# Pool-engine ordering of the square sums against the low halves in the mixer's main loop, and early evaluation of sync-engine counts and offsets

A Trainium2 kernel in raw Bass, reviewed for correctness before it was run.

## The reference

~~~python
import numpy as np
import jax
import jax.numpy as jnp
def _softmax(x, axis=-1):
    return jax.nn.softmax(x, axis=axis)
def _gelu(x):
    return jax.nn.gelu(x, approximate=True)
def _silu(x):
    return jax.nn.silu(x)
def _sigmoid(x):
    return jax.nn.sigmoid(x)
def _layernorm(x, axis=-1, eps=1e-05):
    m = jnp.mean(x, axis=axis, keepdims=True)
    v = jnp.var(x, axis=axis, keepdims=True)
    return (x - m) / jnp.sqrt(v + eps)
def _scatter_add(tgt, idx, src, axis=0):
    return tgt.at[idx].add(src)
def _segment_sum(src, seg, n):
    return jax.ops.segment_sum(src, seg, n)
kernel_name = 'mk_adaln_d1_jaxref_r4_671407'
def setup_inputs(seed: int=0):
    np.random.seed(seed)
    _w = jnp.asarray
    def _L0_attn_setup():
        import jax, jax.numpy as jnp
        import numpy as np
        EPS = 1.1920929e-07
        def _rms(x):
            return x * jax.lax.rsqrt(jnp.mean(x * x, axis=-1, keepdims=True) + EPS)
        key = jax.random.key(seed)
        k0, k1, k2, k3 = jax.random.split(key, 4)
        B, S, D, DFF = (4, 512, 512, 2048)
        x = jax.random.normal(k0, (B, S, D), dtype=jnp.float32)
        w_qkv = jax.random.normal(k1, (3 * D, D), dtype=jnp.float32) * 0.02
        w_swiglu = jax.random.normal(k2, (2 * DFF, D), dtype=jnp.float32) * 0.02
        w_out = jax.random.normal(k3, (D, DFF), dtype=jnp.float32) * 0.02
        return {'x': x, 'w_qkv': w_qkv, 'w_swiglu': w_swiglu, 'w_out': w_out}
    _L0_attn_in = _L0_attn_setup()
    def _L0_ffn_setup():
        import jax, jax.numpy as jnp
        import numpy as np
        _FP4_LUT = jnp.array([0.0, 0.5, 1.0, 1.5, 2.0, 3.0, 4.0, 6.0, -0.0, -0.5, -1.0, -1.5, -2.0, -3.0, -4.0, -6.0], dtype=jnp.float32)
        GROUP_SIZE = 128
        EPS = 1e-06
        def _dequant_fp4(packed_i32, scales_f16, group_size):
            out_f, in_p = packed_i32.shape
            w = packed_i32.astype(jnp.uint32)
            shifts = jnp.arange(8, dtype=jnp.uint32) * 4
            nib = w[:, :, None] >> shifts & jnp.uint32(15)
            vals = _FP4_LUT[nib.astype(jnp.int32)].reshape(out_f, in_p * 8)
            s = scales_f16.astype(jnp.float32).T
            s_full = jnp.repeat(s, group_size, axis=1)
            return vals * s_full
        key = jax.random.key(seed)
        k1, k2, k3, k4, k5 = jax.random.split(key, 5)
        B, S, H, I = (4, 512, 512, 1408)
        x = jax.random.normal(k1, (B, S, H), dtype=jnp.float32)
        gate_up_packed = jax.random.randint(k2, (2 * I, H // 8), 0, 2147483647, dtype=jnp.int32)
        gate_up_scales = jax.random.uniform(k3, (H // GROUP_SIZE, 2 * I), dtype=jnp.float32).astype(jnp.float16)
        down_packed = jax.random.randint(k4, (H, I // 8), 0, 2147483647, dtype=jnp.int32)
        down_scales = jax.random.uniform(k5, (I // GROUP_SIZE, H), dtype=jnp.float32).astype(jnp.float16)
        return {'x': x, 'gate_up_packed': gate_up_packed, 'gate_up_scales': gate_up_scales, 'down_packed': down_packed, 'down_scales': down_scales}
    _L0_ffn_in = _L0_ffn_setup()
    _L0_c = _w((lambda *s: np.random.randn(*s).astype(np.float32) * 0.05)(1, 512))
    _L0_wmod = _w((lambda *s: np.random.randn(*s).astype(np.float32) * 0.05)(512, 6 * 512) * 512 ** (-0.5))
    _d = {'L0_attn_x': _L0_attn_in['x'], 'L0_attn_w_qkv': _L0_attn_in['w_qkv'], 'L0_attn_w_swiglu': _L0_attn_in['w_swiglu'], 'L0_attn_w_out': _L0_attn_in['w_out'], 'L0_ffn_gate_up_packed': _L0_ffn_in['gate_up_packed'], 'L0_ffn_gate_up_scales': _L0_ffn_in['gate_up_scales'], 'L0_ffn_down_packed': _L0_ffn_in['down_packed'], 'L0_ffn_down_scales': _L0_ffn_in['down_scales'], 'L0_c': _L0_c, 'L0_wmod': _L0_wmod}
    _x0 = _d['L0_attn_x']
    _d['L0_attn_x'] = jax.random.normal(jax.random.fold_in(jax.random.key(seed), 1), (1, 4096, 512), dtype=_x0.dtype)
    del _x0
    return _d
def reference(L0_attn_x, L0_attn_w_qkv, L0_attn_w_swiglu, L0_attn_w_out, L0_ffn_gate_up_packed, L0_ffn_gate_up_scales, L0_ffn_down_packed, L0_ffn_down_scales, L0_c, L0_wmod):
    def _L0_attn_ref(x, w_qkv, w_swiglu, w_out):
        import jax, jax.numpy as jnp
        import numpy as np
        EPS = 1.1920929e-07
        def _rms(x):
            return x * jax.lax.rsqrt(jnp.mean(x * x, axis=-1, keepdims=True) + EPS)
        qkv = _rms(x) @ w_qkv.T
        q, k, v = jnp.split(qkv, 3, axis=-1)
        q = _rms(q)
        k = _rms(k)
        w = jnp.exp(k)
        kv_cum = jnp.cumsum(w * v, axis=1)
        w_cum = jnp.cumsum(w, axis=1)
        y = jax.nn.sigmoid(q) * (kv_cum / (w_cum + 1e-06))
        uv = y @ w_swiglu.T
        u, g = jnp.split(uv, 2, axis=-1)
        return x + u * jax.nn.silu(g) @ w_out.T
    def _L0_ffn_ref(x, gate_up_packed, gate_up_scales, down_packed, down_scales):
        import jax, jax.numpy as jnp
        import numpy as np
        _FP4_LUT = jnp.array([0.0, 0.5, 1.0, 1.5, 2.0, 3.0, 4.0, 6.0, -0.0, -0.5, -1.0, -1.5, -2.0, -3.0, -4.0, -6.0], dtype=jnp.float32)
        GROUP_SIZE = 128
        EPS = 1e-06
        def _dequant_fp4(packed_i32, scales_f16, group_size):
            out_f, in_p = packed_i32.shape
            w = packed_i32.astype(jnp.uint32)
            shifts = jnp.arange(8, dtype=jnp.uint32) * 4
            nib = w[:, :, None] >> shifts & jnp.uint32(15)
            vals = _FP4_LUT[nib.astype(jnp.int32)].reshape(out_f, in_p * 8)
            s = scales_f16.astype(jnp.float32).T
            s_full = jnp.repeat(s, group_size, axis=1)
            return vals * s_full
        I = gate_up_packed.shape[0] // 2
        w_gu = _dequant_fp4(gate_up_packed, gate_up_scales, GROUP_SIZE)
        w_down = _dequant_fp4(down_packed, down_scales, GROUP_SIZE)
        gate_up = jnp.einsum('bsh,oh->bso', x, w_gu)
        gate, up = (gate_up[..., :I], gate_up[..., I:])
        h = jax.nn.silu(gate) * up
        y = jnp.einsum('bsi,hi->bsh', h, w_down)
        rms = jnp.sqrt(jnp.mean(y * y, axis=-1, keepdims=True) + EPS)
        return y / rms
    x = L0_attn_x
    mod = (_silu(L0_c) @ L0_wmod).reshape(L0_c.shape[0], 6, 1, -1)
    sa, ca, ga, sb, cb, gb = (mod[:, 0], mod[:, 1], mod[:, 2], mod[:, 3], mod[:, 4], mod[:, 5])
    ga = (2 * (ga >= 0) - 1) * jnp.maximum(jnp.abs(ga), 0.25)
    gb = (2 * (gb >= 0) - 1) * jnp.maximum(jnp.abs(gb), 0.25)
    h = _layernorm(x, axis=-1) * (1 + ca) + sa
    x = x + ga * _L0_attn_ref(h, L0_attn_w_qkv, L0_attn_w_swiglu, L0_attn_w_out)
    h = _layernorm(x, axis=-1) * (1 + cb) + sb
    x = x + gb * _L0_ffn_ref(h, L0_ffn_gate_up_packed, L0_ffn_gate_up_scales, L0_ffn_down_packed, L0_ffn_down_scales)
    return x
_drawn_inputs = setup_inputs
def setup_inputs(seed=0):
    import zlib
    import numpy as np
    out = dict(_drawn_inputs(seed))
    spreads = {}
    factors = {'L0_attn_w_qkv': 8.0, 'L0_attn_w_swiglu': 8.0, 'L0_attn_w_out': 8.0}
    for name, (base, spread) in spreads.items():
        noise = np.random.default_rng([zlib.crc32(name.encode()), seed]).standard_normal(out[name].shape)
        drawn = base * np.exp(spread * noise) if base else spread * noise
        out[name] = jnp.asarray(drawn.astype(out[name].dtype))
    for name, factor in factors.items():
        out[name] = (out[name] * factor).astype(out[name].dtype)
    return out
~~~

## The kernel before

This version deadlocked:

~~~text
DeadlockException: Deadlock detected!
simulate(): machine quiescent with 19 timeline(s) still parked — deadlock:
  core 0 I-103: parked on SemWait { wait: SyncWait { sync_type: semaphore, id: 158, ant_name: Some("a_decoded"), wait_mode: sem_ge_imm, wait_value: Some(2), wait_reg: None }, receive_overhead_ns: 0 }
  core 0 I-1104: parked on SemWait { wait: SyncWait { sync_type: semaphore, id: 120, ant_name: Some("a_sq_sum"), wait_mode: sem_ge_imm, wait_value: Some(27), wait_reg: None }, receive_overhead_ns: 12 }
  core 0 I-4184: parked on SemWait { wait: SyncWait { sync_type: semaphore, id: 120, ant_name: Some("a_sq_sum"), wait_mode: sem_ge_imm, wait_value: Some(25), wait_reg: None }, receive_overhead_ns: 8 }
  core 0 I-4186: parked on DeviceAcquire { device: Engine { engine: Activation, component: WAIT_STAGE }, role: OTHER, parts: DeviceParts { mask: 65535, mode: 0 } }
  core 0 I-5070: parked on SemWait { wait: SyncWait { sync_type: semaphore, id: 167, ant_name: Some("a_UG_high"), wait_mode: sem_ge_imm, wait_value: Some(5), wait_reg: None }, receive_overhead_ns: 35 }
  core 0 I-5072: parked on DeviceAcquire { device: Engine { engine: Pool, component: WAIT_STAGE }, role: OTHER, parts: DeviceParts { mask: 65535, mode: 0 } }
  core 0 I-5758: parked on SemWait { wait: SyncWait { sync_type: semaphore, id: 165, ant_name: Some("a_g_silu"), wait_mode: sem_ge_imm, wait_value: Some(6), wait_reg: None }, receive_overhead_ns: 7 }
[cut]
~~~

Parts that the change does not touch are left out, as marked.

~~~python
from contextlib import ExitStack
import concourse.bass as bass
from concourse import mybir
ALU = mybir.AluOpType
ACT = mybir.ActivationFunctionType
F32 = mybir.dt.float32
F16 = mybir.dt.float16
BF16 = mybir.dt.bfloat16
I32 = mybir.dt.int32
P = 128
def program(nc, xT, wqkvT, wswT, woutT, packed, gu_scales, down_scales, c_col, wmod, outT):
    D, S = xT.shape
    T = 512
    NB = S // T
    DT = D // P
    FT = woutT.shape[0] // P
    I_T = gu_scales.shape[1] // 2
    GU = DT * 2 * I_T * P
    QKV = 3 * DT
    DOWN = I_T * D
    LN_EPS, RMS_EPS, CUM_EPS, FFN_EPS = 1e-5, 1.1920929e-07, 1e-6, 1e-6
    xT_t = xT.rearrange("(c p) s -> p c s", p=P)
    outT_t = outT.rearrange("(c p) s -> p c s", p=P)
    h_dram = nc.dram_tensor("h_scratch", [D, S], F32, kind="Internal").ap()
    x1_dram = nc.dram_tensor("x1_scratch", [D, S], F32, kind="Internal").ap()
    h_t = h_dram.rearrange("(c p) s -> p c s", p=P)
    x1_t = x1_dram.rearrange("(c p) s -> p c s", p=P)
    gu_dram = nc.dram_tensor("gu_scratch", [P, GU], BF16, kind="Internal").ap()
    down_hi_dram = nc.dram_tensor("down_hi_scratch", [P, DOWN], F16, kind="Internal").ap()
    down_lo_dram = nc.dram_tensor("down_lo_scratch", [P, DOWN], BF16, kind="Internal").ap()
    whole = ExitStack()
    with whole:
        def sem(name):
            return whole.enter_context(nc.semaphore(name))
        def keep(name, shape, dt):
            return whole.enter_context(nc.sbuf_tensor(name, shape, dt))
        mod = keep("mod", [P, 24], F32)
        ones = keep("ones", [P, P], F32)
        eps = keep("eps", [P, 3], F32)
        bank = [whole.enter_context(nc.psum_tensor(f"bank{i}", [P, T], F32)) for i in range(8)]
        SA, CA, GA, SB, CB, GB = (slice(DT * i, DT * i + DT) for i in range(6))
        mixer(nc, locals())
        ffn(nc, locals())
def counts(eng, *values):
    return [n if isinstance(n, int) else eng.snap(eng.to_reg(n)) for n in values]
def mixer(nc, v):
    P_, T, NB, DT, FT, QKV, S = P, v["T"], v["NB"], v["DT"], v["FT"], v["QKV"], v["S"]
    mod, ones, eps, bank = v["mod"], v["ones"], v["eps"], v["bank"]
    SA, CA, GA = v["SA"], v["CA"], v["GA"]
    GB = v["GB"]
    xT_t, h_t, x1_t = v["xT_t"], v["h_t"], v["x1_t"]
    GU, DOWN = v["GU"], v["DOWN"]
    CUM_EPS = v["CUM_EPS"]
    GU_CHUNKS, DOWN_CHUNKS = 4, 2
    CHUNKS = GU_CHUNKS + DOWN_CHUNKS
    CH = GU // (NB * GU_CHUNKS)
    assert CH * NB * GU_CHUNKS == GU and CH * NB * DOWN_CHUNKS == DOWN
    with ExitStack() as ctx:
        def sb(name, shape, dt):
            return ctx.enter_context(nc.sbuf_tensor(name, shape, dt))
        def sem(name):
            return v["sem"]("a_" + name)
        wqkv = sb("wqkv", [P, 2, DT, QKV * P], F16)
        wsw = sb("wsw", [P, 2, DT, 2 * FT * P], F16)
        wout = sb("wout", [P, 2, FT, DT * P], F16)
        X = sb("X", [P, DT, T], F32)
        H = sb("H", [P, 2, DT, T], F16)
        K = sb("K", [P, DT, T], F32)
        V = sb("V", [P, DT, T], F32)
        Q = sb("Q", [P, DT, T], F32)
        Y = sb("Y", [P, 2, DT, T], F16)
        SQ = sb("SQ", [P, 2, T], F32)
        RS = sb("RS", [P, T], F32)
        RD = sb("RD", [P, 2, T], F32)
        late = sb("late", [P, 4 * T], F32)
        UG = late[:, 0:2 * T].bitcast(F16).rearrange("p (b h t) -> p b h t", b=2, h=2)
        G = late[:, 2 * T:3 * T]
        XR = late[:, 3 * T:4 * T]
        HR = sb("HR", [P, T], F32)
        run = sb("run", [P, T], BF16)
        carry = sb("carry", [P, 2, DT], F32)
        cc = sb("cc", [P, 2, DT], F32)
        gtmp = sb("gtmp", [P, 3, 2 * DT], F32)
        U_BANK, G_BANK, R_BANK, O_BANK = bank[0], bank[1], bank[2:4], bank[4:8]
        MEAN, VAR, HSQ, KSQ, QSQ = range(5)
        SLOT = [0, 1, 0, 1, 0]
        WAVE = {VAR: 0, HSQ: 1, KSQ: 2, QSQ: 3}
        word = sb("word", [P, 2, CH], I32)
        row = sb("row", [P, 2, CH], F16)
        low3 = sb("low3", [P, CH], I32)
        bit3 = sb("bit3", [P, CH], I32)
        t1 = sb("t1", [P, CH], F32)
        t2 = sb("t2", [P, CH], F32)
        val = sb("val", [P, CH], BF16)
        val_hi = sb("val_hi", [P, CH], F16)
        lane = sb("lane", [P, 1], I32)
        shift = sb("shift", [P, 1], I32)
# ... lines 98 to 144 left out
        decoded = sem("decoded")
        part_stored = sem("part_stored")
        y_ready = sem("y_ready")
        Y_high = sem("Y_high")
        Y_low = sem("Y_low")
        u_done = sem("u_done")
        g_done = sem("g_done")
        g_silu = sem("g_silu")
        ug_ready = sem("ug_ready")
        UG_high = sem("UG_high")
        UG_low = sem("UG_low")
        out_used = sem("out_used")
        res_loaded = sem("res_loaded")
        res_sum = sem("res_sum")
        x1_ready = sem("x1_ready")
        x1_stored = sem("x1_stored")
        def tok(b):
            return bass.ds(b * T, T)
        wq_src = v["wqkvT"].rearrange("(c p) n -> p c n", p=P)
        ws_src = v["wswT"].rearrange("(c p) n -> p c n", p=P)
        wo_src = v["woutT"].rearrange("(c p) n -> p c n", p=P)
        pieces = [(wqkv[:, :, :, n * T:(n + 1) * T], wq_src[:, :, n * T:(n + 1) * T]) for n in range(QKV * P // T)]
        pieces += [(wsw[:, :, :, n * T:(n + 1) * T], ws_src[:, :, n * T:(n + 1) * T]) for n in range(2 * FT * P // T)]
        pieces += [(wout[:, :, n * DT:(n + 1) * DT, :], wo_src[:, n * DT:(n + 1) * DT, :]) for n in range(FT // DT)]
        NQ = QKV * P // T
        STAGES = [K[:], V[:], Q[:], Y[:].rearrange("p a c t -> p (a c t)").bitcast(F32).rearrange("p (c t) -> p c t", t=T),
                  late[:].rearrange("p (c t) -> p c t", t=T)]
        def stage_of(n):
            return n if n < NQ else NQ + (n - NQ) % 2
        def stage_uses(n):
            return sum(1 for m in range(n + 1) if stage_of(m) == stage_of(n))
        wmod_t = v["wmod"].rearrange("(k p) n -> p k n", p=P)
        wmod_sb = [wsw[:, 1, :, :].rearrange("p c n -> p (c n)").bitcast(F32),
                   wout[:].rearrange("p h c n -> p (h c n)").bitcast(F32)]
        HALF = 3 * DT * P
        assert DT * HALF <= DT * FT * P
        n_wout = len(pieces) - FT // DT
        block = ctx.enter_context(nc.Block())
        @block.sync
        def _(sp):
            def load_x(b):
                if not (isinstance(b, int) and b == 0):
                    sp.wait_ge(H_low, DT * b)
                sp.dma_start(X[:], xT_t[:, :, tok(b)]).then_inc(x_loaded, 16)
            def store_h(b):
                sp.wait_ge(h_ready, DT * (b + 1))
                sp.dma_start(h_t[:, :, tok(b)], X[:]).then_inc(h_stored, 16)
            def residual(b):
                stored, = counts(sp, 16 * (b + 1))
                sp.wait_ge(h_stored, stored)
                for c in range(DT):
                    free, ready = counts(sp, 16 * (DT * b + c), DT * b + c + 1)
                    sp.wait_ge(x1_stored, free)
                    sp.dma_start(XR, xT_t[:, c, tok(b)]).then_inc(res_loaded, 16)
                    sp.dma_start(HR[:], h_t[:, c, tok(b)]).then_inc(res_loaded, 16)
                    sp.wait_ge(x1_ready, ready)
                    sp.dma_start(x1_t[:, c, tok(b)], XR).then_inc(x1_stored, 16)
            def load_words(b, k):
                at = (GU_CHUNKS * b + k) * CH if k < GU_CHUNKS else GU + (DOWN_CHUNKS * b + k - GU_CHUNKS) * CH
                if k >= 2:
                    sp.wait_ge(words_used, CHUNKS * b + k - 1)
                elif not (isinstance(b, int) and b == 0):
                    sp.wait_ge(words_used, CHUNKS * b)
                sp.dma_start(word[:, k % 2, :], v["packed"][:, bass.ds(at, CH)]).then_inc(words_loaded[k % 2], 16)
                if k >= GU_CHUNKS:
                    if not (isinstance(b, int) and b == 0):
                        sp.wait_ge(decoded, CHUNKS * b)
                    sp.dma_start(row[:, k - GU_CHUNKS, :],
                                 v["down_scales"][:, bass.ds((DOWN_CHUNKS * b + k - GU_CHUNKS) * CH, CH)].to_broadcast([P, CH])
                                 ).then_inc(rows_loaded, 16)
            def store_values(b, k):
                sp.wait_ge(decoded, CHUNKS * b + k + 1)
                if k < GU_CHUNKS:
                    sp.dma_start(v["gu_dram"][:, bass.ds((GU_CHUNKS * b + k) * CH, CH)], val[:]).then_inc(part_stored, 16)
                else:
                    at = bass.ds((DOWN_CHUNKS * b + k - GU_CHUNKS) * CH, CH)
                    sp.dma_start(v["down_hi_dram"][:, at], val_hi[:]).then_inc(part_stored, 16)
                    sp.dma_start(v["down_lo_dram"][:, at], val[:]).then_inc(part_stored, 16)
            def load_piece(n):
                if n >= NQ + 2:
                    sp.wait_ge(w_low, n - 1)
                if n == n_wout:
                    sp.wait_ge(mod_summed, 2)
                sp.dma_start(STAGES[stage_of(n)], pieces[n][1]).then_inc(w_loaded[stage_of(n)], 16)
            def load_wmod(half):
                for k in range(DT):
                    sp.dma_start(wmod_sb[half][:, k * HALF:(k + 1) * HALF],
                                 wmod_t[:, k, half * HALF:(half + 1) * HALF]).then_inc(wmod_loaded, 16)
            sp.dma_start(cc[:, 0, :], v["c_col"]).then_inc(c_loaded, 16)
            load_x(0)
            load_wmod(0)
            for n in range(NQ + 2):
                load_piece(n)
            store_h(0)
            load_x(1)
            load_wmod(1)
            for n in range(NQ + 2, n_wout):
                load_piece(n)
            load_piece(n_wout)
            store_h(1)
            for n in range(n_wout + 1, len(pieces)):
                load_piece(n)
            def iteration(b, s1):
                load_words(b, 0)
                load_words(b, 1)
                if s1:
                    load_x(b + 2)
                store_values(b, 0)
                load_words(b, 2)
                store_values(b, 1)
                load_words(b, 3)
                if s1:
                    store_h(b + 2)
                for k in range(2, CHUNKS):
                    store_values(b, k)
                    if k + 2 < CHUNKS:
                        load_words(b, k + 2)
                residual(b)
            iteration(0, True)
            with sp.Fori(1, NB - 2) as b:
                iteration(b, True)
# ... lines 266 to 268 left out
            sp.wait_ge(x1_stored, 16 * DT * NB)
            sp.wait_ge(part_stored, 16 * (CHUNKS + DOWN_CHUNKS) * NB)
        @block.tensor
        def _(pe):
            def reduce(kind, b):
                slot = SLOT[kind]
                if kind == MEAN:
                    pe.wait_ge(tile_sum, 3 * (b + 1))
                else:
                    pe.wait_ge(sq_sum, 3 * (4 * b + WAVE[kind] + 1))
                if kind in (HSQ,):
                    pe.wait_ge(centred, DT * (b + 1))
                elif kind == QSQ:
                    pe.wait_ge(root, 4 * b + 2)
                elif kind == KSQ:
                    pe.wait_ge(root, 4 * b + 1)
                elif not (isinstance(b, int) and b == 0):
                    pe.wait_ge(root, 4 * b)
                nc.tensor.matmul(R_BANK[slot][:], ones[:], RS[:], start=True, stop=True).then_inc(reduced, 1)
            def three_pass(out, w, x, kt, last_kt, first=0):
                for k in range(kt):
                    for pw, px in ((0, 0), (1, 0), (0, 1)):
                        mm = nc.tensor.matmul(out, w(pw, k), x(px, k), start=(k == 0 and pw == 0 and px == 0),
                                              stop=(k == kt - 1 and px == 1))
                return mm
            def qkv(b):
                pe.wait_ge(H_high, DT * (b + 1))
                pe.wait_ge(H_low, DT * (b + 1))
                n = 0
                for part in (1, 0, 2):
                    for c in range(DT):
                        out = bank[n % 2]
                        col = (part * DT + c) * P
                        if n >= 2:
                            pe.wait_ge(qkv_out, QKV * b + n - 1)
                        elif not (isinstance(b, int) and b == 0):
                            if not (isinstance(b, int) and b == 1):
                                pe.wait_ge((ug_ready, g_silu)[n], FT * (b - 1))
                            pe.wait_ge(qkv_out, QKV * b)
# ... lines 308 to 313 left out
            def output(b, j):
                pe.wait_ge(UG_high, FT * b + j + 1)
                pe.wait_ge(UG_low, FT * b + j + 1)
                if j == 0 and not (isinstance(b, int) and b == 0):
                    pe.wait_ge(res_sum, DT * b)
                for c in range(DT):
# ... lines 320 to 322 left out
                mm.then_inc(out_used, 1)
            def swiglu(b, s2, s1):
                pe.wait_ge(Y_high, DT * (b + 1))
                pe.wait_ge(Y_low, DT * (b + 1))
                for j in range(FT):
                    for which, out, done, read in ((1, G_BANK, g_done, g_silu), (0, U_BANK, u_done, ug_ready)):
                        if j == 0:
                            if not (isinstance(b, int) and b == 0):
                                pe.wait_ge(read, FT * b)
                            pe.wait_ge(qkv_out, QKV * (b + 2 if s2 else b + 1))
                        else:
                            pe.wait_ge(read, FT * b + j)
                        col = (which * FT + j) * P
                        three_pass(out[:], lambda pw, k: wsw[:, pw, k, col:col + P],
                                   lambda px, k: Y[:, px, k, :], DT, 0).then_inc(done, 1)
                    if s1 and j in (1, 5, 10):
                        reduce({1: MEAN, 5: VAR, 10: HSQ}[j], b + 2)
                    if j:
                        output(b, j - 1)
                output(b, FT - 1)
            def iteration(b, s2, s1):
                if s2:
                    qkv(b + 1)
                swiglu(b, s2, s1)
            pe.wait_ge(const_ready, 1)
            pe.wait_ge(c_silu, 1)
# ... lines 349 to 357 left out
            modulation(0)
            reduce(VAR, 0)
            reduce(HSQ, 0)
            pe.wait_ge(w_low, NQ)
            pe.wait_ge(w_high, NQ)
            qkv(0)
            modulation(1)
            for kind in (MEAN, VAR, HSQ):
                reduce(kind, 1)
            pe.wait_ge(w_low, len(pieces))
# ... lines 368 to 374 left out
        def _(act):
            def square(kind, b, src, ready, per, c0=0):
                use = 4 * b + WAVE[kind]
                for c in range(DT):
                    act.wait_ge(ready, per * b + c0 + c + 1)
                    if c >= 2:
                        act.wait_ge(sq_sum, 3 * use + 1)
                    elif not (isinstance(b, int) and b == 0 and kind == VAR):
                        act.wait_ge(sq_sum, 3 * use - 1 + c)
                    nc.scalar.activation(SQ[:, c % 2, :], src[:, c, :], ACT.Square).then_inc(squared, 1)
            def sqrt(kind, b):
                slot = SLOT[kind]
                use = 4 * b + WAVE[kind]
                act.wait_ge(reduced, 5 * b + kind + 1)
                if kind == VAR:
                    if not (isinstance(b, int) and b == 0):
                        act.wait_ge(k_norm, DT * b)
                elif kind == HSQ:
                    if not (isinstance(b, int) and b == 0):
                        act.wait_ge(q_norm, DT * b)
                elif kind == KSQ:
                    act.wait_ge(scaled, DT * (b + 1))
                else:
                    act.wait_ge(hn_ready, DT * (b + 1))
                nc.scalar.activation(RD[:, slot, :], R_BANK[slot][:], ACT.Sqrt,
                                     bias=eps[:, (0 if kind == VAR else 1):(1 if kind == VAR else 2)]).then_inc(root, 1)
            def s1_var(b):
                square(VAR, b, X, centred, DT)
            def s1_h(b):
                square(HSQ, b, X, h_ready, DT)
            def s1_split(b):
                for c in range(DT):
                    act.wait_ge(hn_ready, DT * b + c + 1)
                    if c == 0 and not (isinstance(b, int) and b == 0):
                        act.wait_ge(qkv_done, QKV * b)
                    nc.scalar.activation(H[:, 0, c, :], X[:, c, :], ACT.Copy).then_inc(H_high, 1)
# ... lines 411 to 413 left out
            def s2_copies(b):
                if isinstance(b, int) and b == 0:
                    act.wait_ge(w_low, NQ)
                else:
                    act.wait_ge(Y_low, DT * b)
                    act.wait_ge(Y_high, DT * b)
# ... lines 420 to 438 left out
            def s2_split(b):
                if not (isinstance(b, int) and b == 0):
                    act.wait_ge(u_done, FT * b)
                else:
                    act.wait_ge(w_low, len(pieces))
                for c in range(DT):
                    act.wait_ge(y_ready, DT * b + c + 1)
                    nc.scalar.activation(Y[:, 0, c, :], V[:, c, :], ACT.Copy).then_inc(Y_high, 1)
            def silu(b, j):
                act.wait_ge(g_done, FT * b + j + 1)
                if not (isinstance(b, int) and b == 0 and j == 0):
                    act.wait_ge(UG_low, FT * b + j)
                nc.scalar.activation(G, G_BANK[:], ACT.Silu).then_inc(g_silu, 1)
            def high(b, j):
                act.wait_ge(ug_ready, FT * b + j + 1)
                if j >= 2:
                    act.wait_ge(out_used, FT * b + j - 1)
                elif not (isinstance(b, int) and b == 0):
                    act.wait_ge(out_used, FT * b)
                nc.scalar.activation(UG[:, j % 2, 0, :], G, ACT.Copy).then_inc(UG_high, 1)
            def iteration(b, s2, s1):
                if s2:
                    s2_copies(b + 1)
                    sqrt(KSQ, b + 1)
                    sqrt(QSQ, b + 1)
                for j in range(FT):
# ... lines 465 to 467 left out
                    if s2 and j == 3:
                        s2_exp_q(b + 1)
                    if s1 and j == 4:
                        s1_var(b + 2)
                    if s1 and j == 6:
                        sqrt(VAR, b + 2)
                    if s1 and j == 9:
                        s1_h(b + 2)
                    if s1 and j == 11:
                        sqrt(HSQ, b + 2)
                    high(b, j)
                    if s1 and j == 14:
                        s1_split(b + 2)
                if s2:
# ... lines 482 to 489 left out
            split(0)
            sqrt(VAR, 0)
            split(1)
            s1_h(0)
            split(2)
            sqrt(HSQ, 0)
            s1_split(0)
            s2_copies(0)
            sqrt(KSQ, 0)
            sqrt(QSQ, 0)
            s2_exp(0)
            s1_var(1)
            s2_exp_q(0)
            sqrt(VAR, 1)
            s1_h(1)
            sqrt(HSQ, 1)
            s1_split(1)
            s2_split(0)
            iteration(0, True, True)
            with act.Fori(1, NB - 2) as b:
                iteration(b, True, True)
            iteration(NB - 2, True, False)
            iteration(NB - 1, False, False)
        @block.gpsimd
        def _(pool):
            def add_squares(kind, b):
                use = 4 * b + WAVE[kind]
                pool.wait_ge(reduced, 5 * b + kind)
                pool.wait_ge(squared, DT * use + 2)
                nc.gpsimd.tensor_tensor(RS[:], SQ[:, 0, :], SQ[:, 1, :], ALU.add).then_inc(sq_sum, 1)
                for c in range(2, DT):
                    pool.wait_ge(squared, DT * use + c + 1)
                    pool.wait_ge(sq_sum, 3 * use + c - 1)
                    nc.gpsimd.tensor_tensor(RS[:], RS[:], SQ[:, c % 2, :], ALU.add).then_inc(sq_sum, 1)
            def add_x(b):
                pool.wait_ge(x_loaded, 16 * (b + 1))
                if not (isinstance(b, int) and b == 0):
                    pool.wait_ge(reduced, 5 * b)
                nc.gpsimd.tensor_tensor(RS[:], X[:, 0, :], X[:, 1, :], ALU.add).then_inc(tile_sum, 1)
                for c in range(2, DT):
                    pool.wait_ge(tile_sum, 3 * b + c - 1)
                    nc.gpsimd.tensor_tensor(RS[:], RS[:], X[:, c, :], ALU.add).then_inc(tile_sum, 1)
            def weigh(b):
                for c in range(DT):
                    pool.wait_ge(k_exp, DT * b + c + 1)
                    pool.wait_ge(qkv_out, QKV * (b + 1))
                    nc.gpsimd.tensor_tensor(V[:, c, :], K[:, c, :], V[:, c, :], ALU.mult).then_inc(wv_ready, 1)
            def low(b, j):
                pool.wait_ge(UG_high, FT * b + j + 1)
                nc.gpsimd.tensor_tensor(UG[:, j % 2, 1, :], G, UG[:, j % 2, 0, :], ALU.subtract).then_inc(UG_low, 1)
            def iteration(b, s2, s1):
                if s2:
                    add_squares(KSQ, b + 1)
                    add_squares(QSQ, b + 1)
                for j in range(FT):
                    low(b, j)
                    if s1 and j == 0:
                        add_x(b + 2)
                    if s2 and j == 2:
                        weigh(b + 1)
                    if s1 and j == 4:
                        add_squares(VAR, b + 2)
                    if s1 and j == 9:
                        add_squares(HSQ, b + 2)
            def split(n):
                pool.wait_ge(w_loaded[stage_of(n)], 16 * stage_uses(n))
                if n == NQ:
                    pool.wait_ge(mod_summed, 1)
                nc.gpsimd.tensor_copy(pieces[n][0][:, 0], STAGES[stage_of(n)]).then_inc(w_high_pool, 1)
            nc.gpsimd.iota(lane[:], pattern=[[0, 1]], base=0, channel_multiplier=1).then_inc(lane_ready, 1)
            add_x(0)
            add_squares(VAR, 0)
            add_squares(HSQ, 0)
            for n in range(NQ, NQ + 3):
                split(n)
            add_squares(KSQ, 0)
            split(NQ + 3)
            split(NQ + 4)
            add_squares(QSQ, 0)
            split(NQ + 5)
            add_x(1)
            split(NQ + 6)
            weigh(0)
            split(NQ + 7)
            add_squares(VAR, 1)
            split(NQ + 8)
            add_squares(HSQ, 1)
            for n in range(NQ + 9, len(pieces)):
                split(n)
            iteration(0, True, True)
            with pool.Fori(1, NB - 2) as b:
                iteration(b, True, True)
            iteration(NB - 2, True, False)
            iteration(NB - 1, False, False)
        @block.vector
        def _(dve):
            def inverse(kind, b):
                n = 4 * b + WAVE[kind] + 1
                dve.wait_ge(root, n)
                nc.vector.reciprocal(RD[:, SLOT[kind], :], RD[:, SLOT[kind], :]).then_inc(recip, 1)
                dve.wait_ge(recip, n)
            def times(dst, a, b_, done):
                nc.vector.tensor_tensor(dst, a, b_, ALU.mult).then_inc(done, 1)
            def s1_centre(b):
                dve.wait_ge(reduced, 5 * b + MEAN + 1)
                for c in range(DT):
                    nc.vector.tensor_tensor(X[:, c, :], X[:, c, :], R_BANK[SLOT[MEAN]][:], ALU.subtract).then_inc(centred, 1)
            def s1_modulate(b):
                dve.wait_ge(squared, DT * (4 * b + WAVE[VAR] + 1))
                for c in range(DT):
                    times(X[:, c, :], X[:, c, :], RD[:, SLOT[VAR], :], scaled)
                for c in range(DT):
                    dve.wait_ge(scaled, DT * b + c + 1)
                    nc.vector.tensor_scalar(X[:, c, :], X[:, c, :], mod[:, CA][:, c:c + 1], mod[:, SA][:, c:c + 1],
                                            ALU.mult, ALU.add).then_inc(h_ready, 1)
            def s1_norm(b):
                dve.wait_ge(h_stored, 16 * (b + 1))
                dve.wait_ge(squared, DT * (4 * b + WAVE[HSQ] + 1))
                for c in range(DT):
                    times(X[:, c, :], X[:, c, :], RD[:, SLOT[HSQ], :], hn_ready)
            def s1_low(b):
                for c in range(DT):
# ... lines 612 to 616 left out
            def s2_norm_q(b):
                for c in range(DT):
                    times(Q[:, c, :], Q[:, c, :], RD[:, SLOT[QSQ], :], q_norm)
            def scan(b, buf, which, ready, done, copied):
                for c in range(DT):
                    dve.wait_ge(ready, DT * b + c + 1)
                    dve.wait_ge(wv_ready, DT * b + c + 1)
                    if not (isinstance(b, int) and b == 0):
                        dve.wait_ge(copied, DT * b)
                    first = isinstance(b, int) and b == 0
                    nc.vector.tensor_tensor_scan(buf[:, c, :], run[:], buf[:, c, :],
                                                 0.0 if first else carry[:, which, c:c + 1],
                                                 ALU.mult, ALU.add).then_inc(done, 1)
            def keep_last(b, buf, which, done, copied):
# ... lines 631 to 667 left out
            def decode_chunk(b, k):
# ... lines 669 to 682 left out
                dve.wait_ge(decode[3], n)
                stored = (CHUNKS + DOWN_CHUNKS) * b + k + max(k - GU_CHUNKS, 0)
                if not (isinstance(stored, int) and stored == 0):
                    dve.wait_ge(part_stored, 16 * stored)
                if k < GU_CHUNKS:
                    nc.vector.tensor_tensor(val[:], t1[:], t2[:], ALU.mult).then_inc(decoded, 1)
                else:
                    m = DOWN_CHUNKS * b + k - GU_CHUNKS + 1
                    nc.vector.tensor_tensor(t1[:], t1[:], t2[:], ALU.mult).then_inc(decode[4], 1)
                    dve.wait_ge(decode[4], 2 * m - 1)
                    dve.wait_ge(rows_loaded, 16 * m)
                    nc.vector.tensor_tensor(t1[:], t1[:], row[:, k - GU_CHUNKS, :], ALU.mult).then_inc(decode[4], 1)
                    dve.wait_ge(decode[4], 2 * m)
                    nc.vector.tensor_copy(val_hi[:], t1[:]).then_inc(decode[5], 1)
                    dve.wait_ge(decode[5], m)
                    nc.vector.tensor_tensor(val[:], t1[:], val_hi[:], ALU.subtract).then_inc(decoded, 1)
                dve.wait_ge(decoded, n)
            def iteration(b, s2, s1):
                if s2:
                    inverse(KSQ, b + 1)
                for j in range(FT):
                    hidden(b, j)
                    if s2:
# ... lines 706 to 722 left out
                        if j == 13:
                            s2_y(n)
                    if s1:
                        n = b + 2
                        if j == 2:
                            s1_centre(n)
                        if j == 7:
                            inverse(VAR, n)
                        if j == 8:
                            s1_modulate(n)
                        if j == 12:
                            inverse(HSQ, n)
                        if j == 13:
                            s1_norm(n)
# ... lines 737 to 743 left out
            def split(n):
                if n < NQ:
                    dve.wait_ge(w_high, n + 1)
                else:
                    dve.wait_ge(w_high_pool, n - NQ + 1)
                nc.vector.tensor_tensor(pieces[n][0][:, 1], STAGES[stage_of(n)], pieces[n][0][:, 0],
# ... lines 750 to 780 left out
            split(0)
            inverse(VAR, 0)
            s1_modulate(0)
            split(1)
            split(2)
            inverse(HSQ, 0)
            s1_norm(0)
            s1_low(0)
# ... lines 789 to 802 left out
            split(NQ + 7)
            inverse(VAR, 1)
            s1_modulate(1)
            s2_denominator(0)
            split(NQ + 8)
            s2_invert(0, 0)
            s2_invert(0, 1)
            inverse(HSQ, 1)
            s1_norm(1)
            for n in range(NQ + 9, len(pieces)):
# ... lines 813 to 823 left out
def ffn(nc, v):
    T, NB, DT, I_T, GU, D = v["T"], v["NB"], v["DT"], v["I_T"], v["GU"], v["D"]
    mod, ones, eps, bank = v["mod"], v["ones"], v["eps"], v["bank"]
    SB, CB, GB = v["SB"], v["CB"], v["GB"]
    x1_t, outT_t = v["x1_t"], v["outT_t"]
    NSUM = DT - 1
    with ExitStack() as ctx:
        def sb(name, shape, dt):
            return ctx.enter_context(nc.sbuf_tensor("f_" + name, shape, dt))
        def sem(name):
            return v["sem"]("f_" + name)
        DOWN = v["DOWN"]
        gu_16 = sb("gu_16", [P, 2 * I_T, DT], F16)
        gu_s = sb("gu_s", [P, 2 * I_T, DT], F32)
        down_hi = sb("down_hi", [P, DOWN], F16)
        down_lo = sb("down_lo", [P, DOWN], BF16)
        values = sb("values", [P, GU], BF16)
        N = sb("N", [P, DT, T], F32)
        H = sb("H", [P, 2, 2, DT, T], F16)
        SQ = sb("SQ", [P, 2, T], F32)
        SQY = sb("SQY", [P, 2, T], F32)
        RS = sb("RS", [P, T], F32)
        RSY = sb("RSY", [P, T], F32)
        RV = sb("RV", [P, T], F32)
        RY = sb("RY", [P, T], F32)
        A = sb("A", [P, 3, 4, T], F32)
        HH = sb("HH", [P, 3, 2, T], F16)
        Y = sb("Y", [P, DT, T], F32)
        X = sb("X", [P, DT, T], F32)
        EV = bank[0:3]
        R = bank[3]
        O = bank[4:8]
        def slot(j):
            return 2 if j == I_T - 1 else j % 2
        GROUPS = 2 * DT
        EV_BANK = [m % 3 for m in range(GROUPS)]
        def before(m):
            if m >= 3:
                return 0, m - 3
            return 1, max(k for k in range(GROUPS) if EV_BANK[k] == EV_BANK[m])
        gu_loaded, down_loaded = sem("gu_loaded"), sem("down_loaded")
        scales_loaded, scales_ready = sem("scales_loaded"), sem("scales_ready")
# ... lines 866 to 874 left out
        def tok(b):
            return bass.ds(b * T, T)
        def first(b):
            return isinstance(b, int) and b == 0
        def blocks(eng, iteration):
            iteration(0, 0, False, True)
            iteration(1, 1, True, True)
            iteration(2, 0, True, True)
            with eng.Fori(3, NB - 2, 2) as b:
                iteration(b, 1, True, True)
                iteration(b + 1, 0, True, True)
            iteration(NB - 1, 1, True, False)
        def slot_free(eng, done, b, j):
            if j < 2:
                if not first(b):
                    eng.wait_ge(done, I_T * b - 2 + j)
            elif j == I_T - 1:
                if not first(b):
                    eng.wait_ge(done, I_T * b)
            else:
                eng.wait_ge(done, I_T * b + j - 1)
        @block.sync
        def _(sp):
            sp.dma_start(gu_16[:], v["gu_scales"]).then_inc(scales_loaded, 16)
            sp.dma_start(N[:], x1_t[:, :, tok(0)]).then_inc(n_loaded, 16)
            sp.dma_start(values[:], v["gu_dram"]).then_inc(gu_loaded, 16)
            sp.dma_start(down_hi[:], v["down_hi_dram"]).then_inc(down_loaded, 16)
            sp.dma_start(down_lo[:], v["down_lo_dram"]).then_inc(down_loaded, 16)
# ... lines 903 to 918 left out
        def _(pe):
            def bank_free(means, variances, ys):
                for s, n in ((centred, means * DT), (var_root, variances), (y_root, ys)):
                    if not (isinstance(n, int) and n <= 0):
                        pe.wait_ge(s, n)
            def mean(b):
# ... lines 925 to 985 left out
        def _(act):
            def squares(b, ring, src, ready, done, sums):
                for c in range(DT):
                    act.wait_ge(ready, DT * b + c + 1)
                    if c >= 2:
                        act.wait_ge(sums, NSUM * b + 1)
# ... lines 992 to 1197 left out
def kernel(L0_attn_x, L0_attn_w_qkv, L0_attn_w_swiglu, L0_attn_w_out, L0_ffn_gate_up_packed,
# ... lines 1199 to 1219 left out
    args = [nc.dram_tensor(name, a.shape, mybir.dt.from_np(a.dtype), kind="ExternalInput").ap() for name, a in arrays.items()]
    D, S = arrays["xT"].shape
    outT = nc.dram_tensor("outT", (D, S), F32, kind="ExternalOutput").ap()
# ... lines 1223 to 1226 left out
~~~

## The change

In each mixer iteration the Pool engine now sums the variance and RMS squares of block b+2 before it forms the low half of hidden tile 4 or 9. This matches the Activation queue, which issues those squares before the matching high half. On the sync engine, wait counts and DRAM byte offsets that depend on the loop variable are evaluated ahead of the waits that precede their use. `counts` now calls `compute_val` and hands the expressions back, in place of snapping registers.

~~~diff
--- before.py
+++ after.py
@@ -41,9 +41,12 @@
         SA, CA, GA, SB, CB, GB = (slice(DT * i, DT * i + DT) for i in range(6))
         mixer(nc, locals())
         ffn(nc, locals())
 def counts(eng, *values):
-    return [n if isinstance(n, int) else eng.snap(eng.to_reg(n)) for n in values]
+    for n in values:
+        if not isinstance(n, int):
+            eng.compute_val(n)
+    return values
 def mixer(nc, v):
     P_, T, NB, DT, FT, QKV, S = P, v["T"], v["NB"], v["DT"], v["FT"], v["QKV"], v["S"]
     mod, ones, eps, bank = v["mod"], v["ones"], v["eps"], v["bank"]
     SA, CA, GA = v["SA"], v["CA"], v["GA"]
@@ -189,19 +192,22 @@
             def store_h(b):
                 sp.wait_ge(h_ready, DT * (b + 1))
                 sp.dma_start(h_t[:, :, tok(b)], X[:]).then_inc(h_stored, 16)
             def residual(b):
-                stored, = counts(sp, 16 * (b + 1))
+                stored, free, ready = counts(sp, 16 * (b + 1), 16 * DT * b, DT * b + 1)
                 sp.wait_ge(h_stored, stored)
                 for c in range(DT):
-                    free, ready = counts(sp, 16 * (DT * b + c), DT * b + c + 1)
+                    if c:
+                        free, ready = counts(sp, 16 * (DT * b + c), DT * b + c + 1)
                     sp.wait_ge(x1_stored, free)
                     sp.dma_start(XR, xT_t[:, c, tok(b)]).then_inc(res_loaded, 16)
                     sp.dma_start(HR[:], h_t[:, c, tok(b)]).then_inc(res_loaded, 16)
                     sp.wait_ge(x1_ready, ready)
                     sp.dma_start(x1_t[:, c, tok(b)], XR).then_inc(x1_stored, 16)
             def load_words(b, k):
                 at = (GU_CHUNKS * b + k) * CH if k < GU_CHUNKS else GU + (DOWN_CHUNKS * b + k - GU_CHUNKS) * CH
+                if k >= GU_CHUNKS:
+                    counts(sp, (DOWN_CHUNKS * b + k - GU_CHUNKS) * CH * 2)
                 if k >= 2:
                     sp.wait_ge(words_used, CHUNKS * b + k - 1)
                 elif not (isinstance(b, int) and b == 0):
                     sp.wait_ge(words_used, CHUNKS * b)
@@ -212,13 +218,15 @@
                     sp.dma_start(row[:, k - GU_CHUNKS, :],
                                  v["down_scales"][:, bass.ds((DOWN_CHUNKS * b + k - GU_CHUNKS) * CH, CH)].to_broadcast([P, CH])
                                  ).then_inc(rows_loaded, 16)
             def store_values(b, k):
+                at = (GU_CHUNKS * b + k) * CH if k < GU_CHUNKS else (DOWN_CHUNKS * b + k - GU_CHUNKS) * CH
+                counts(sp, at * 2)
                 sp.wait_ge(decoded, CHUNKS * b + k + 1)
+                at = bass.ds(at, CH)
                 if k < GU_CHUNKS:
-                    sp.dma_start(v["gu_dram"][:, bass.ds((GU_CHUNKS * b + k) * CH, CH)], val[:]).then_inc(part_stored, 16)
+                    sp.dma_start(v["gu_dram"][:, at], val[:]).then_inc(part_stored, 16)
                 else:
-                    at = bass.ds((DOWN_CHUNKS * b + k - GU_CHUNKS) * CH, CH)
                     sp.dma_start(v["down_hi_dram"][:, at], val_hi[:]).then_inc(part_stored, 16)
                     sp.dma_start(v["down_lo_dram"][:, at], val[:]).then_inc(part_stored, 16)
             def load_piece(n):
                 if n >= NQ + 2:
@@ -541,17 +549,17 @@
                 if s2:
                     add_squares(KSQ, b + 1)
                     add_squares(QSQ, b + 1)
                 for j in range(FT):
+                    if s1 and j == 4:
+                        add_squares(VAR, b + 2)
+                    if s1 and j == 9:
+                        add_squares(HSQ, b + 2)
                     low(b, j)
                     if s1 and j == 0:
                         add_x(b + 2)
                     if s2 and j == 2:
                         weigh(b + 1)
-                    if s1 and j == 4:
-                        add_squares(VAR, b + 2)
-                    if s1 and j == 9:
-                        add_squares(HSQ, b + 2)
             def split(n):
                 pool.wait_ge(w_loaded[stage_of(n)], 16 * stage_uses(n))
                 if n == NQ:
                     pool.wait_ge(mod_summed, 1)
~~~

## The check

The check is the build for the chip, then a run in the instruction-level simulator with its race detector on. The run must end, and the outputs must be finite and agree with the reference within bounds. The ways it can end:

A. it passes
B. a data race: two accesses to the same memory (SBUF, PSUM or DRAM) that nothing orders, a PSUM bank conflict among them
C. a semaphore race: a wait that different increments can meet, or an increment or clear that is not ordered with a wait and can change what the wait sees
D. deadlock or hang: instructions wait on each other for ever, whether the build finds the cycle, the simulator stops, or the run times out
E. NaN or inf turns up in an output or on the way
F. wrong values: finite, but they differ from the reference by more than the check allows
G. a read of memory that was never written or still holds another tile's data, or an access out of bounds
H. the build refuses the kernel: no space, an operand or instruction that the hardware rules do not allow, or a check of the builder such as low-precision accumulation
I. the chip stops the program with an error

## The review, before the run

**The old cycle.** At b=0, j=4, ACT runs `s1_var(2)` before `high(0, 4)`. VAR of block 2 is use 8, so squares c=2 and c=3 wait `sq_sum >= 25`. Pool ran `low(0, 4)` first, which waits `UG_high >= 5`, and that comes from `high(0, 4)`. PE sat in `reduce(VAR, 2)` on `sq_sum >= 27`, and DVE in `hidden(0, 5)` on `g_silu >= 6`. All four match the report.

**j=4 after the change.**
- Pool has finished `low(0, 3)`, whose `high(0, 3)` is earlier on ACT.
- `add_squares(VAR, 2)` waits `reduced >= 11`, the MEAN matmul at PE j=1. It also waits `squared >= 34`, the first two squares, which need only `sq_sum` 23 and 24.
- The first add brings `sq_sum` to 25, ACT issues squares 2 and 3, and the sum reaches 27.
- ACT runs `high(0, 4)`, needing `ug_ready >= 5` and `out_used >= 3`. The latter is output 2, issued at PE j=3.
- Pool then runs `low(0, 4)`, and PE's `output(0, 4)` comes after its reduce. No cycle.

**j=6 to j=9.**
- ACT `sqrt(VAR, 2)` at j=6 waits `reduced >= 12`, from PE j=5.
- DVE inverts at j=7 and modulates at j=8. Neither needs a later ACT step.
- `s1_h(2)` at ACT j=9 waits `h_ready`, from DVE j=8.
- Pool `add_squares(HSQ, 2)` now precedes `low(0, 9)`, so the j=4 argument repeats with use 9.
- PE reduces at j=10 with `sq_sum >= 30`, and ACT takes the root at j=11.

**Other Pool steps.** `add_x` at j=0 waits for data and `reduced >= 10`. `weigh` at j=2 waits `k_exp`. Neither waits on ACT work behind a high half that still needs Pool, and the stopped run had already passed both.

**Buffers touched by the move.**
- RS: each sum waits `reduced >= 5 * b + kind`, so the previous matmul has read it. Safe.
- SQ: slots are reused only after `3 * use - 1 + c` or `3 * use + 1`. Safe.
- G: `silu(b, j)` waits `UG_low >= FT * b + j`, so a later `low` only delays it. Safe.
- UG: `high` waits `out_used` and `low` waits `UG_high`. Safe.

**Later trips.** Each block adds 5 to `reduced` and 12 to `sq_sum`, and the prologue leaves 8 and 18. Iterations 0 to 5 run with s1, and 6 and 7 without it on every engine shown. The formulas hold.

**Sync queue.** `store_h(b + 2)` sits between chunks 1 and 2 and needs `h_ready` from DVE j=8. DVE's `s1_norm` at j=13 needs that store. Chunk 1 must therefore be decoded before j=13, and chunk 3 after `s1_modulate`. The decode positions are not shown. The old stop, with one chunk decoded by j=4, is consistent with this.

**counts.** Integers pass through unchanged. In `Fori` the body recomputes from `b` each trip, and nothing rewrites `b` inside it. `free` is `16 * DT * b` for c=0, as before. `store_values` uses the same offsets as before, and what `counts` returns for the `* 2` expressions is dropped. The remaining risk is the `compute_val` call itself or register pressure.

**Semaphore doubt.** The row loads for chunks 4 and 5 share `rows_loaded`, and nothing makes row 4 land before row 5 is issued. DVE waits `16 * m` for the first. The Trainium skill's DMA page warns that two transfers in flight on one semaphore can fill each other's count. The words use two semaphores, the rows one. The line is unchanged, and both loads are on one queue with a decode wait between their issues.

**Numerics.** No arithmetic changes.

**Least trust.** The unshown DVE steps after j=5, which the stopped run never reached, and then `rows_loaded`.

A 70%, B 4%, C 6%, D 10%, E 1%, F 3%, G 1%, H 5%, I 0%.

Forecast: A

## The result

The version passed the check.

## Why

**The printed stop fixes the cycle.** With FT = 16 and DT = 4, the values identify the trips.
- Pool's `UG_high` wait for 5 is `low(0, 4)`.
- ACT's `sq_sum` wait for 25 is `3 * use + 1` with use 8, the third square of VAR for block 2.
- PE's wait for 27 is `reduce(VAR, 2)`.

**Code order before the change.** In ACT's j = 4 trip, `s1_var(b + 2)` stands before `high(b, j)`. In Pool's j = 4 trip, `low(b, j)` stood before `add_squares(VAR, b + 2)`. ACT waited inside `s1_var(2)` for the first add, which stood behind `low(0, 4)`. Pool waited in `low(0, 4)` for `high(0, 4)`, which stood behind `s1_var(2)`.

**Code order after.** Pool meets `add_squares(VAR, b + 2)` first.
- It needs `reduced >= 11`, reached by PE's MEAN matmul for block 2 at j = 1.
- It needs `squared >= 34`. The first two squares of use 8 need `sq_sum` 23 and 24, and 24 is already there after QSQ of block 1.
- The first add makes 25, ACT issues the other two squares, and the sum reaches 27.
- ACT then runs `high(0, 4)` and Pool runs `low(0, 4)`.

At j = 9 the same order holds with use 9: ACT waits for 28 and PE's reduce at j = 10 waits for 30.

**The slot is narrow (variants not run).**
- Moving only the j = 4 call would stop at j = 9: ACT would wait for `sq_sum` 28 and Pool for `UG_high` 10.
- Placing the VAR sum before `low(0, 3)` would make Pool wait for `squared >= 34`. ACT would sit in `silu(0, 4)` on `UG_low >= 4`, which `low(0, 3)` provides. This takes `silu` to come before `s1_var` in ACT's trip. That line is left out, but DVE's old wait for `g_silu` 6 fits it.
- Placing it after `low(0, 4)` is the old stop.

**The buffers stay ordered.** Each moved sum first writes RS after `pool.wait_ge(reduced, 5 * b + kind)`, so the previous matmul has read it. `square` reuses SQ slots only after `3 * use - 1 + c` or `3 * use + 1`. After the first tile, `silu` does not overwrite G until `act.wait_ge(UG_low, FT * b + j)` holds, so a later `low` delays the next `silu`, and PE's `output` through its own `UG_low` wait, but does not expose G.

**Later trips.** Each full block adds 5 to `reduced` and 12 to `sq_sum`. The prologue leaves 8 and 18, which agrees with the formulas in the loop.

**Sync-engine arithmetic.** `counts` now returns the same expressions that the waits use. For c = 0, `16 * DT * b` equals the old `16 * (DT * b + c)`. The store offsets are the same expression, named earlier. A wrong count or offset here could have shown as a race, a stop or wrong values, and the run showed none.

**What is not settled.** No run shown separates the reorder from the `counts` edits. The old stop shows that the old order at j = 4 cannot run with the rest as printed. That the same holds at j = 9 follows from the code alone. Whether the early evaluation was needed for the pass is unknown. Most of DVE's decode schedule is left out, so only the passing run vouches for it.

## On a chip

The row loads of chunks 4 and 5 share `rows_loaded`, and no sync-engine line waits for the first to land before the second is issued. The Trainium skill's page "DMA: Bandwidth & Descriptors" says that two DMAs in flight on one semaphore can fill each other's count. No chip run is shown.

## The review in hindsight

The forecast was right. The step that decided it was deriving the trips from the stop's semaphore values and then replaying j = 4 with the new order: 24 is already present, the first add makes 25, the sum reaches 27, and only then do `high(0, 4)` and `low(0, 4)` follow. It repeated the argument for j = 9 with use 9 and did not assume that one repaired trip covers the other.

It also checked that delaying `low` cannot expose G or UG, since `silu` waits on `UG_low` and `low` on `UG_high`.

Its 10% on a further deadlock rested on DVE steps after j = 5, which the stopped run never reached and whose decode positions are left out. That reserve was fair. The `rows_loaded` doubt is a correct reading of the sync engine's code. The pass shows that the detector raised nothing there, not that the sharing is safe on a chip.

One gap: the review did not test the neighbouring positions. Showing that the sum must stand between `low(0, 3)` and `low(0, 4)` would have made the argument for the new place tighter.

## What to carry to other kernels

When two in-order engines exchange work in both directions, list each queue's steps for one trip side by side. If one engine does A before B, the partner's step that releases the middle of A must come before its step that waits for B. Turn the parked wait values of a deadlock into loop trips, then check every other trip with the same pair of calls, because the run stops at the first. When a step is moved earlier, check as well that its own inputs do not depend on the step it now precedes.
